# A change to a kernel

A Trainium2 kernel in raw Bass. Each change is traced through the code before it is run; then its result is given, and at the end why.

## The inputs

From the reference program:

~~~python
kernel_name = 'mk_xattn_ffn_d2_seqx_r4_24dd04'
~~~

The reference program's inputs, by name, type and shape:

~~~text
x: float32 [16, 256, 256]
ctx_1024: float32 [16, 120, 256]
fside_BxSxS2_0: float32 [16, 256, 120]
mask_BxS2_bf1: bool [16, 120]
L0_xattn_Wq: float32 [1024, 256]
L0_xattn_Wkv: float32 [2048, 256]
L0_xattn_Wout: float32 [256, 1024]
L0_xattn_b_out: float32 [256]
L0_ffn_Wg: float32 [8, 256]
L0_ffn_W1: float32 [8, 512, 256]
L0_ffn_W2: float32 [8, 256, 512]
L0_ffn_W3: float32 [8, 512, 256]
L1_xattn_Wq: float32 [256, 256]
L1_xattn_bq: float32 [256]
L1_xattn_Wk: float32 [256, 256]
L1_xattn_bk: float32 [256]
L1_xattn_Wv: float32 [256, 256]
L1_xattn_bv: float32 [256]
L1_xattn_beta_risk: float32 []
L1_xattn_beta_prio: float32 []
L1_xattn_beta_impl: float32 []
L1_ffn_weight: float32 [256, 256]
L1_ffn_aux_weight1: float32 [256, 256]
L1_ffn_aux_weight2: float32 [256, 256]
L1_ffn_bias: float32 [256]
~~~

## The kernel

This version passes the check below. Parts that the changes do not touch are left out, as marked.

~~~python
import itertools
from collections import namedtuple
from contextlib import ExitStack
import concourse.bass as bass
from concourse import mybir
ALU = mybir.AluOpType
ACT = mybir.ActivationFunctionType
AX = mybir.AxisListType
F32 = mybir.dt.float32
F32R = mybir.dt.float32r
I32 = mybir.dt.int32
U32 = mybir.dt.uint32
# ... lines 13 to 15 left out
P = 128
B, S, D = 16, 256, 256
J = 120
H, DH = 16, 64
INNER = H * DH
TT = S // P
KD = D // P
MI = INNER // P
GROUPS = 4
HG = H // GROUPS
NT = B * TT
E, CAP, HID = 8, 512, 512
QT = CAP // P
# ... lines 29 to 48 left out
class Batch4:
# ... lines 50 to 55 left out
    def real(self):
        return not isinstance(self.n, int) or 0 <= self.n < B
    def at_least(self, n):
        return not isinstance(self.n, int) or self.n >= n
def pipeline(eng, body):
    for n in range(-1, 4):
        body(Batch(0, n))
    with eng.Fori(2, (B - 2) // 2) as i:
        for c in range(2):
# ... lines 65 to 71 stand in the diff
        def ps(name):
            return ctx.enter_context(nc.psum_tensor("ap_" + name, [P, 512], F32))
        def sem(name):
            return ctx.enter_context(nc.semaphore("a_" + name))
# ... lines 76 to 86 left out
        xres = [sb(f"xres{n}", [P, TT, D]) for n in range(2)]
# ... lines 88 to 90 left out
        mask8 = sb("mask8", [P, B * J], U8)
        bias = sb("bias", [P, B, J], BF16)
        xt = [sb(f"xt{n}", [P, KD, S]) for n in range(2)]
        xth = [sb(f"xth{n}", [P, KD, S], F32R) for n in range(2)]
        xtl = [sb(f"xtl{n}", [P, KD, S], F32R) for n in range(2)]
        qt = [sb(f"qt{n}", [P, MI, S]) for n in range(2)]
# ... lines 97 to 99 left out
        negmax = [sb(f"negmax{n}", [P, 2, TT * 2]) for n in range(2)]
        den = [sb(f"den{n}", [P, 2, TT * 2]) for n in range(2)]
        rden = [sb(f"rden{n}", [P, 2, TT * 2]) for n in range(2)]
        pt = [sb(f"pt{n}", [J, 2, 2, S]) for n in range(2)]
# ... lines 104 to 110 stand in the diff
        var = [sb(f"var{n}", [P, TT]) for n in range(2)]
        rstd_x = [sb(f"rstd_b{n}", [P, TT]) for n in range(2)]
        rstd_x1 = [sb(f"rstd_second{n}", [P, TT]) for n in range(2)]
        sim_ps = [ps("sim0"), ps("sim1")]
        t_ps = [ps("t0"), ps("t1")]
# ... lines 116 to 134 left out
        x1_done, xn1_done = sem("x1_done"), sem("xn1_done")
        kinds = ("v", "k", "q", "y", "x1t", "gate")
        made = {k: sem("made_" + k) for k in kinds}
        xres_ready = sem("xres_ready")
        out = {k: x1_done if k == "y" else sem("out_" + k) for k in kinds}
        xt_hi, xt_lo = sem("xt_hi"), sem("xt_lo")
        sim_done, biased, maxed, shifted = sem("sim_done"), sem("biased"), sem("maxed"), sem("shifted")
        exped, summed, inverted, normed = sem("exped"), sem("summed"), sem("inverted"), sem("normed")
        pt_made, pt_out = sem("pt_made"), sem("pt_out")
# ... lines 144 to 150 stand in the diff
        xn1_out = xn1_dram.rearrange("(b t p) c -> b p t c", p=P, t=TT)
        JOBS = ([[("k", 0, 2), ("k", 0, 3), ("q", 1, 0)],
                 [("q", 1, 1), ("q", 1, 2), ("x1t", -2, 0)],
                 [("y", -1, 0), ("v", 1, 0)],
                 [("q", 1, 3), ("v", 1, 1), ("gate", -2, 0)]],
                [[("q", 1, 0), ("q", 1, 1)],
                 [("q", 1, 2), ("q", 1, 3), ("x1t", -2, 0)],
                 [("y", -1, 0), ("k", 1, 0)],
                 [("k", 1, 1), ("v", 1, 0), ("v", 1, 1), ("gate", -2, 0)]])
        PARTS = {"v": 2, "k": 2, "q": 4, "y": 1, "x1t": 1, "gate": 1}
        flat = [(par, g, n) for par in range(2) for g in range(GROUPS) for n in range(len(JOBS[par][g]))]
# ... lines 162 to 167 left out
        def before_last(beta, g, n):
            for at in range(flat.index((beta.par, g, n)) - 2, -2 * len(flat), -2):
                par, g0, n0 = flat[at % len(flat)]
                kind, rel, part = JOBS[par][g0][n0]
                b = beta.shift(2 * (at // len(flat)) + par - beta.par + rel)
                if b.real() and not (kind == "y" and final(b)):
                    return kind, b, part
# ... lines 175 to 180 stand in the diff
            return isinstance(b.n, int) and b.n == B - 2
        def output_at(b, bank, t):
            return sim_ps[t][:, 0:D] if final(b) else bank[:, t * D:(t + 1) * D]
        def columns(name):
            n = int(name[1])
            return slice(512 * n, 512 * n + 512) if name[0] == "v" else slice(256 * n, 256 * n + 256)
# ... lines 187 to 198 left out
        def groups(beta, g):
            late = (beta.shift(-1), g + 2) if g < 2 else (beta, g - 2)
# ... lines 201 to 205 left out
        def _(sp):
# ... lines 207 to 216 left out
            def load_context(b):
                if b.at_least(2):
                    sp.wait_ge(ctx_lo, b.turn)
                sp.dma_start(ctxt[:, :, :, :], io["ctxp"][b.turn]).then_inc(ctx_in, 16)
            def load_piece(name):
                src = {"q": io["wqt"], "k": io["wkt"], "v": io["wvt"], "o": io["wot"]}[name[0]]
                src = src[:, 4 * int(name[1]):4 * int(name[1]) + 4, :] if name[0] == "o" else src[:, int(name[1])]
                if name[0] == "o":
                    sp.wait_ge(wv_lo, int(name[1]) + 1)
# ... lines 226 to 232 stand in the diff
                load_piece(name)
            load_context(Batch(0, 0))
            load_piece("k0")
# ... lines 236 to 240 left out
            sp.dma_start(mask8[:, :], io["mask"].rearrange("(a b) j -> a (b j)", a=1).to_broadcast([P, B * J])).then_inc(mask_in, 16)
# ... lines 242 to 244 left out
            sp.dma_start(bout[:, :], io["bout"].rearrange("(a c) -> a c", a=1).to_broadcast([P, D])).then_inc(small_in, 16)
            sp.dma_start(wgt[:, :, :], io["wgt"]).then_inc(small_in, 16)
            load_piece("o0")
            load_piece("o1")
            def block_of(beta):
                c = beta.shift(2)
                if c.real() and c.at_least(2):
                    load_x(c)
                    load_rows(c)
                    if c.par == 0:
# ... lines 255 to 261 stand in the diff
                if beta.shift(1).real():
                    load_residual(beta.shift(1))
# ... lines 264 to 270 stand in the diff
                (lh, ll), (rh, rl) = lhs, rhs
                nc.tensor.matmul(out_ap, lh, rh, start=start, stop=False)
                nc.tensor.matmul(out_ap, lh, rl, start=False, stop=False)
# ... lines 274 to 277 left out
            for n in range(4):
                pe.wait_ge(w_in[PIECES[n]], 16)
                for k in range(KD):
                    last = nc.tensor.matmul((t_ps + pv_ps)[n][:, 0:256], average[:, :],
                                            raw(PIECES[n])[:, k, :], start=k == 0, stop=k == KD - 1)
                last.then_inc(mean_made, 1)
            def output(b, bank, first, last_group, tiles=range(TT)):
                pe.wait_ge(o_hi, nth(b, last_group))
                pe.wait_ge(o_lo, nth(b, last_group))
                for t in tiles:
                    rows = slice(t * P, (t + 1) * P)
                    for m in range(2 * first, 2 * last_group):
                        last = mm3(output_at(b, bank, t), (oth[:, m, rows], otl[:, m, rows]),
                                   (wo[0][:, m, :], wo[1][:, m, :]), m == 0, m == MI - 1)
                return last
            def job(beta, g, n):
                kind, rel, part = JOBS[beta.par][g][n]
                b = beta.shift(rel)
                if not b.real():
# ... lines 297 to 303 stand in the diff
                if not b.at_least(1) and kind == "v":
                    pe.wait_ge(wv_lo, part + 1)
                if kind == "v":
                    if part == 0:
                        pe.wait_ge(ctx_lo, b.turn + 1)
                    for k in range(KD):
                        cols = slice(part * 512, part * 512 + 512)
                        last = mm3(bank[0:J, :], (ctxh[:, k, p, :], ctxl[:, k, p, :]),
                                   (wv[0][:, k, cols], wv[1][:, k, cols]), k == 0, k == KD - 1)
                elif kind == "k":
                    if part == 0:
                        pe.wait_ge(ctx_lo, b.turn + 1)
                    for m in range(2):
                        mi = 2 * part + m
                        cols = slice(mi * P, mi * P + P)
                        for k in range(KD):
                            last = mm3(bank[:, m * 2 * J:(m + 1) * 2 * J], (wk[0][:, k, cols], wk[1][:, k, cols]),
                                       (ctxh[:, k, :, :].rearrange("p a j -> p (a j)"), ctxl[:, k, :, :].rearrange("p a j -> p (a j)")),
                                       k == 0, k == KD - 1)
                elif kind == "q":
                    if part == 0:
                        pe.wait_ge(xt_lo, b.n + 1)
                    for m in range(2):
                        mi = 2 * part + m
                        cols = slice(mi * P, mi * P + P)
                        for k in range(KD):
                            last = mm3(bank[:, m * S:(m + 1) * S], (wq[0][:, k, cols], wq[1][:, k, cols]),
                                       (xth[p][:, k, :], xtl[p][:, k, :]), k == 0, k == KD - 1)
                elif kind == "y":
                    if not b.at_least(1):
# ... lines 334 to 351 stand in the diff
                last.then_inc(made[kind], 1)
            def sim(b, g):
                pe.wait_ge(out["k"], 2 * (b.n - b.par) + g + 1)
# ... lines 355 to 358 left out
                for t in range(TT):
                    for hh in range(2):
                        for odd in range(2):
                            m, rows = 2 * g + hh, slice(DH * odd, DH * odd + DH)
                            at = (t * 2 + hh) * J
                            last = nc.tensor.matmul(sim_ps[odd][:, at:at + J], qt[b.par][rows, m, t * P:(t + 1) * P],
                                                    kt[rows, m, b.par, :], start=True, stop=True)
# ... lines 366 to 380 left out
            def values(b, g):
# ... lines 382 to 389 left out
                for hh in range(2):
                    for odd in range(2):
                        h = HG * g + 2 * hh + odd
                        last = nc.tensor.matmul(pv_ps[g % 2][DH * odd:DH * odd + DH, hh * S:(hh + 1) * S],
                                                v[b.par][:, h * DH:h * DH + DH], pt[g % 2][:, odd, hh, :],
                                                start=True, stop=True)
                last.then_inc(pv_done, 1)
            def last_batch(beta, g):
                bank = job_bank(beta, 2, 0)
# ... lines 399 to 405 stand in the diff
                    values(beta.shift(-1), 3)
                elif g == 2:
                    sim(beta, 2)
                    output(beta.shift(-1), bank, 2, 3, range(1))
                    transposes(beta, 0)
                    output(beta.shift(-1), bank, 3, 4, range(1))
# ... lines 412 to 418 left out
            def block_of(beta):
                for g in range(GROUPS):
# ... lines 421 to 454 left out
        def _(act):
            def lead(name):
# ... lines 457 to 460 left out
                nc.scalar.copy(piece(name, 0), raw(name)).then_inc(w_hi, 1)
            def lead_x(b):
                act.wait_ge(xt_in[b.par], 16 * (b.turn + 1))
                if b.at_least(2):
                    act.wait_ge(made["q"], 4 * (b.n - 1))
                nc.scalar.copy(xth[b.par][:, :, :], xt[b.par][:, :, :]).then_inc(xt_hi, 1)
            def lead_context(b):
                act.wait_ge(ctx_in, 16 * (b.turn + 1))
                if b.at_least(2):
                    act.wait_ge(made["v"], 2 * b.n)
                    act.wait_ge(made["k"], 2 * b.n)
                nc.scalar.copy(ctxh[:, :, :, :], ctxt[:, :, :, :]).then_inc(ctx_hi, 1)
# ... lines 473 to 478 left out
            def job(beta, g, n):
                kind, rel, part = JOBS[beta.par][g][n]
                b = beta.shift(rel)
# ... lines 482 to 488 stand in the diff
                    nc.scalar.copy(v[p][:, part * 512:part * 512 + 512], bank[0:J, :]).then_inc(out["v"], 1)
                elif kind == "k":
                    if b.at_least(2):
                        act.wait_ge(sim_done, 2 * nth(b.shift(-1), part) + 2)
                    nc.scalar.copy(kt[:, 2 * part:2 * part + 2, :, :].rearrange("p a b j -> p (a b j)"),
                                   bank[:, 0:4 * J]).then_inc(out["k"], 1)
                elif kind == "q":
                    if part == 0 and b.at_least(2):
                        act.wait_ge(sim_done, 2 * nth(b.shift(-2), GROUPS))
                    nc.scalar.copy(qt[p][:, 2 * part:2 * part + 2, :].rearrange("p a b -> p (a b)"),
                                   bank[:, :]).then_inc(out["q"], 1)
# ... lines 500 to 506 stand in the diff
                    act.wait_ge(pt_made, 2 * n + odd + 1)
                    if odd == 0 and (b.at_least(1) or g >= 2):
                        act.wait_ge(pv_done, n - 1)
                    nc.scalar.copy(pt[g % 2][:, odd, :, :].rearrange("p a b -> p (a b)"),
                                   t_ps[odd][0:J, :]).then_inc(pt_out, 1)
# ... lines 512 to 518 stand in the diff
                n = nth(b, g)
                if g == 0 and odd == 0:
                    act.wait_ge(rstd_done[0], b.n + 1)
                act.wait_ge(shifted, 2 * n + odd + 1)
# ... lines 523 to 526 left out
            def block_of(beta):
                for g in range(GROUPS):
# ... lines 529 to 560 left out
        def _(pool):
            pool.memset(average[:, :], 1.0 / D).then_inc(consts_set, 1)
            pool.memset(neghalf[:, :], -0.5).then_inc(consts_set, 1)
            pool.memset(ident[:, :], 0.0).then_inc(consts_set, 1)
# ... lines 565 to 578 left out
            def shift(b, g):
                n = nth(b, g)
                for odd in range(2):
                    pool.wait_ge(maxed, 2 * n + odd + 1)
                    ap = prob[g % 4][:, odd, :, :]
                    nc.gpsimd.tensor_tensor(ap, ap, negmax[g % 2][:, odd, :].unsqueeze(2).to_broadcast([P, TT * 2, J]),
                                            ALU.add).then_inc(shifted, 1)
# ... lines 586 to 592 left out
            def add_output_bias(b):
# ... lines 594 to 596 left out
                nc.gpsimd.tensor_tensor(xres[b.par][:, :, :], xres[b.par][:, :, :],
                                        bout[:, :].unsqueeze(1).to_broadcast([P, TT, D]), ALU.add).then_inc(xres_ready, 1)
# ... lines 599 to 624 left out
        def _(dve):
            def lower(out_ap, whole, hi, signal):
                return nc.vector.tensor_tensor(out_ap, whole, hi.bitcast(F32), ALU.subtract).then_inc(signal, 1)
            def statistics(which, b, src):
# ... lines 629 to 637 left out
                if which == 0:
                    if b.at_least(1):
                        dve.wait_ge(rstd_done[0], b.n)
                    nc.vector.tensor_scalar(var[0][:, :], mv[0][:, :, 1], float(DH), DH * EPS, ALU.mult, ALU.add).then_inc(var_done[0], 1)
                else:
                    nc.vector.tensor_scalar(var[1][:, :], mv[1][:, :, 1], EPS, None, ALU.add).then_inc(var_done[1], 1)
# ... lines 644 to 664 left out
            for j in range(3):
                nc.vector.memset(steps[:, 15, j:j + 1], 2 * j + 2).then_inc(steps_set, 1)
            nc.vector.memset(steps[:, 16, :], 1).then_inc(steps_set, 1)
            nc.vector.memset(steps[:, 17, :], 0).then_inc(steps_set, 1)
            dve.wait_ge(steps_set, 5)
            nc.vector.tensor_scalar(steps[:, 14, :], steps[:, 15, :], 2, None, ALU.logical_shift_left).then_inc(steps_set, 1)
            dve.wait_ge(steps_set, 6)
            nc.vector.tensor_scalar(steps[:, 12:14, :], steps[:, 14:16, :], 4, None, ALU.logical_shift_left).then_inc(steps_set, 1)
            dve.wait_ge(steps_set, 7)
            nc.vector.tensor_scalar(steps[:, 8:12, :], steps[:, 12:16, :], 8, None, ALU.logical_shift_left).then_inc(steps_set, 1)
            dve.wait_ge(steps_set, 8)
            nc.vector.tensor_scalar(steps[:, 1:8, :], steps[:, 9:16, :], 16, None, ALU.logical_shift_left).then_inc(steps_set, 1)
# ... lines 677 to 693 left out
            nc.vector.tensor_scalar(bias[:, :, :].rearrange("p b j -> p (b j)"), mask8[:, :], -NEG, NEG,
                                    ALU.mult, ALU.add).then_inc(bias_set, 1)
# ... lines 696 to 698 left out
            def job(beta, g, n):
                kind, rel, part = JOBS[beta.par][g][n]
                b = beta.shift(rel)
                if not b.real() or kind not in ("y", "gate"):
# ... lines 703 to 721 stand in the diff
                    dve.wait_ge(rstd_done[1], b.n + 1)
                    for t in range(TT):
                        last = nc.vector.tensor_scalar(scores[:, :, bass.ds(TT * b.n + t, 1)].rearrange("p e t -> p (e t)"),
                                                       bank[:, t * E:(t + 1) * E], rstd_x1[p][:, t:t + 1], None, ALU.mult)
                    last.then_inc(out["gate"], 1)
            def add_bias(b, g):
# ... lines 728 to 730 left out
                for odd in range(2):
# ... lines 732 to 734 left out
                    nc.vector.tensor_tensor(prob[g % 4][:, odd, :, :], sim_ps[odd][:, 0:4 * J].rearrange("p (a j) -> p a j", j=J),
                                            bias[:, bass.ds(b.n, 1), :].to_broadcast([P, 4, J]), ALU.add).then_inc(biased, 1)
# ... lines 737 to 744 left out
            def sums(b, g):
# ... lines 746 to 749 left out
                nc.vector.tensor_reduce(den[g % 2][:, :, :], prob[g % 4][:, :, :, :], AX.X, ALU.add).then_inc(summed, 1)
# ... lines 751 to 757 left out
            def last_batch(beta, g):
# ... lines 759 to 767 left out
                else:
# ... lines 769 to 776 left out
                    dve.wait_ge(xn1_stored[beta.shift(-1).par], 16 * beta.shift(-1).turn)
            def block_of(beta):
                for g in range(GROUPS):
# ... lines 780 to 786 left out
                    before = (b.shift(-1), GROUPS - 1) if g == 0 else (b, g - 1)
# ... lines 788 to 813 left out
                        rest_x(beta.shift(2))
                    if g == 3 and d.real():
                        if d.at_least(2):
# ... lines 817 to 823 stand in the diff
    RING = 4
    ROUNDS = 17
    FIRST = float(NT * P // 2)
    with ExitStack() as ctx:
        def sb(name, shape, dt=F32):
            return ctx.enter_context(nc.sbuf_tensor("r_" + name, shape, dt))
        def ps(name):
            return ctx.enter_context(nc.psum_tensor("rp_" + name, [P, 512], F32))
        def sem(name):
            return ctx.enter_context(nc.semaphore("r_" + name))
# ... lines 834 to 836 left out
        before = sb("before", [P, P], BF16)
# ... lines 838 to 854 left out
        gsum, count = sb("gsum", [P, E]), sb("count", [P, E])
# ... lines 856 to 898 left out
        ranked, onehot, gathered, found_set, spread, slots_set = late.ranked, late.onehot, late.gathered, late.found_set, late.spread, late.slots_set
        first_gathered = late.first_gathered
        folded, fold_read, bc_set = sem("folded"), sem("fold_read"), sem("bc_set")
# ... lines 902 to 908 stand in the diff
            names += [f"v{2 * i}", f"v{2 * i + 1}", f"k{i}", f"w{i}"]
        shares = [(name, n) for name in names for n in range(SHARES[name[0]])]
        ends = list(itertools.accumulate(THREES))
        FILL = [[(name, None) for name in (EARLY[n] if n < len(EARLY) else ())] + shares[ends[n] - THREES[n]:ends[n]] for n in range(len(THREES))]
        block = ctx.enter_context(nc.Block())
        @block.sync
        def _(sp):
            def load_context(i):
                if i >= 2:
                    sp.wait_ge(ctx_lo, i - 1)
                sp.dma_start(ctxt[i % 2][:, :, :, :], io["ctxp"][i]).then_inc(ctx_in[i % 2], 16)
            sp.dma_start(wq_n[:, :, :], io["wq1"]).then_inc(fold_in[0], 16)
            sp.dma_start(wk_n[:, :, :], io["wk1"]).then_inc(fold_in[0], 16)
            sp.dma_start(bq[:, :], io["bq"]).then_inc(small_in, 16)
            sp.dma_start(bk[:, :], io["bk"]).then_inc(small_in, 16)
            sp.dma_start(wv_t[:, :, :], io["wv1t"]).then_inc(wv_in, 16)
            load_context(0)
            sp.dma_start(w_t[:, :, :], io["ffwt"]).then_inc(fold_in[1], 16)
            sp.dma_start(a1_n[:, :, :], io["ffa1"]).then_inc(fold_in[1], 16)
            load_context(1)
            sp.dma_start(a2_n[:, :, :], io["ffa2"]).then_inc(a2_in, 16)
            for n in range(2):
                sp.dma_start(wraw[n][:, :, :], io["we"][n]).then_inc(expert_in, 16)
# ... lines 932 to 935 left out
        def _(pool):
            pool.memset(blocks[:, :], 1.0).then_inc(consts, 1)
            pool.wait_ge(consts, 1)
            pool.affine_select(out=blocks[:, :].rearrange("p (e t) -> p e t", e=E), in_=blocks[:, :].rearrange("p (e t) -> p e t", e=E),
                               compare_op=ALU.is_ge, fill=0.0, base=0, pattern=[[-16, E], [0, 16]], channel_multiplier=1).then_inc(consts, 1)
            pool.wait_ge(consts, 2)
            pool.affine_select(out=blocks[:, :].rearrange("p (e t) -> p e t", e=E), in_=blocks[:, :].rearrange("p (e t) -> p e t", e=E),
                               compare_op=ALU.is_ge, fill=0.0, base=15, pattern=[[16, E], [0, 16]], channel_multiplier=-1).then_inc(consts, 1)
# ... lines 944 to 961 left out
            pool.memset(before[:, :], -1.0).then_inc(consts, 1)
# ... lines 963 to 975 left out
            pool.memset(late.A[:, 3, :, :], 0.0).then_inc(consts, 1)
# ... lines 977 to 1012 left out
            beside(16)
            lower_context(6)
            beside(ROUNDS)
# ... lines 1016 to 1021 stand in the diff
                                        in_offset=bass.IndirectOffsetOnAxis(ap=slots[:, 0, q:q + 1], axis=0)).then_inc(first_gathered, 16)
        @block.tensor
        def _(pe):
# ... lines 1025 to 1097 left out
            def spread_peaks():
                pe.wait_ge(max_set, 1)
                nc.tensor.matmul(v_ps[1][:, 0:P], peak[:, 0:1].to_broadcast([P, P]), ident[:, :], start=True, stop=True).then_inc(max_all, 1)
            def fill(n):
                for name, part in FILL[n]:
                    if name == "peak":
                        spread_peaks()
                    elif name == "warm":
                        for _ in range(5):
                            nc.tensor.matmul(m_ps[:, 0:P], ident[:, :], ident[:, :], start=True, stop=True)
                    elif name[:7] == "columns":
                        fold_columns(int(name[7]))
                    elif name[:4] == "fold":
                        fold_squares(int(name[4]), [int(name[5])])
                    else:
                        {"k": second_keys, "w": second_bias, "v": second_values}[name[0]](int(name[1:]), part)
# ... lines 1114 to 1134 left out
            for n in range(ROUNDS):
                tally(n)
                fill(n)
            pe.wait_ge(limits_set, 1)
            nc.tensor.transpose(fold_ps[:, 0:P], limits[:, :].bitcast(F32), ident[:, :]).then_inc(limits_turned, 1)
            fill(ROUNDS)
# ... lines 1141 to 1144 left out
            nc.tensor.matmul(cnt_ps[0][:, :], before[:, :], split[:, :, :, :].rearrange("p e s t -> p (e s t)"),
                             start=True, stop=True).then_inc(counted, 1)
            fill(ROUNDS + 1)
            one_hots(0, fold_ps)
            pe.wait_ge(quarter_set, 5)
            pe.wait_ge(fold_read, 3)
# ... lines 1151 to 1157 stand in the diff
        @block.scalar
        def _(act):
            def lead(out_ap, whole):
                nc.scalar.copy(out_ap, whole).then_inc(weight_hi, 1)
            def lead_context(i):
# ... lines 1163 to 1167 left out
                nc.scalar.copy(ctxh[i % RING][:, :, :, :], ctxt[i % 2][:, :, :, :]).then_inc(ctx_hi, 1)
            def lead_expert(part):
                if part == 0:
                    act.wait_ge(expert_in, 32)
                e, w, cols = part // 4, part // 2 % 2, slice((part % 2) * HID, (part % 2 + 1) * HID)
                nc.scalar.copy(up_h[e][:, w, cols], wraw[e][:, w, cols]).then_inc(expert_hi, 1)
# ... lines 1174 to 1196 left out
            def read_values(b):
                act.wait_ge(v_made, b + 1)
                nc.scalar.copy(values[:, b, :], v_ps[b % 2][0:J, 0:D]).then_inc(v_read, 1)
            def read_ffn():
                act.wait_ge(folded, 4)
                nc.scalar.copy(ffn_w[:, :, :].rearrange("p a b -> p (a b)"), square_ps[2][:, :]).then_inc(fold_read, 1)
            def read(n):
                for name, part in FILL[n]:
                    if name == "fold21":
                        read_ffn()
                    elif part == SHARES.get(name[0], 0) - 1:
                        {"k": read_keys, "w": read_bias, "v": read_values}[name[0]](int(name[1:]))
            act.wait_ge(quarter_set, 1)
            for n in range(4):
                rows = slice(32 * n, 32 * n + 32)
                nc.scalar.copy(quarter[rows, 96:128], ident[rows, rows]).then_inc(quarter_set, 1)
# ... lines 1213 to 1220 left out
            nc.scalar.copy(bqb[:, :, :], bq[:, :].unsqueeze(2).to_broadcast([P, KD, P])).then_inc(bc_set, 1)
# ... lines 1222 to 1229 left out
            nc.scalar.copy(w2b[:, :, :], column_ps[:, 2:4].unsqueeze(2).to_broadcast([P, KD, P])).then_inc(bc_set, 1)
            nc.scalar.copy(u_mean[:, :], column_ps[:, 5:6]).then_inc(u_set, 1)
# ... lines 1232 to 1249 left out
            read(12)
            read(13)
            lead_context(5)
            read(14)
            lead_context(6)
            read(15)
            lead_context(7)
            read(16)
            lead_expert(4)
            read(17)
            act.wait_ge(grown_set, 1)
            nc.scalar.activation(grown[:, :, :], grown[:, :, :], ACT.Exp).then_inc(grown_set, 1)
            read(18)
# ... lines 1263 to 1268 stand in the diff
            done = [0]
            def then(ins):
                done[0] += 1
# ... lines 1272 to 1288 left out
            V.tensor_tensor(cand[:, :], flipped[:, :].to_broadcast([P, 3]), steps[:, 1, :], ALU.bitwise_xor).then_inc(cand_set, 1)
            def two_bits(n, thresholds):
                t = slice(0, thresholds)
                reach(n, thresholds)
                V.tensor_tensor(pre[:, t], cand[:, t], flips[:, n, t], ALU.bitwise_xor).then_inc(pre_set, 1)
                if n == 2:
                    V.tensor_reduce(peak[:, :], turned[:, :], AX.X, ALU.max).then_inc(max_set, 1)
                if n == 6:
                    dve.wait_ge(max_all, 1)
                    V.tensor_reduce(expert_max[:, :], v_ps[1][:, 0:P].rearrange("p (e r) -> p e r", e=E), AX.X, ALU.max).then_inc(max_set, 1)
# ... lines 1299 to 1308 left out
            dve.wait_ge(cand_set, ROUNDS + 1)
# ... lines 1310 to 1315 left out
            V.tensor_tensor(split[:, :, 0, :], scores[:, :, :], least, ALU.is_gt).then_inc(split_set, 1)
            V.tensor_tensor(split[:, :, 1, :], scores[:, :, :], least, ALU.is_equal).then_inc(split_set, 1)
            flat = "p e s t -> p (e s t)"
            dve.wait_ge(consts, VALUES)
            dve.wait_ge(counted, ROUNDS + 1)
            then(V.tensor_tensor_scan(running[:, :, :, :].rearrange(flat), keep[:, :, :, :].rearrange(flat), cnt_ps[1][:, :],
                                      0.0, ALU.mult, ALU.add))
            dve.wait_ge(counted, ROUNDS + 2)
# ... lines 1324 to 1346 left out
            def read_slots(n, bank):
                lo, hi = OF[n]
                dve.wait_ge(spread, n + 1)
                V.tensor_scalar(slots[:, lo:hi, :], bank[:, 0:QT * (hi - lo)].rearrange("p (e q) -> p e q", q=QT), FIRST, None,
                                ALU.add).then_inc(slots_set, 1)
# ... lines 1352 to 1367 left out
            V.tensor_reduce(gsum[:, :], grown[:, :, :], AX.X, ALU.add).then_inc(grown_sum, 1)
# ... lines 1369 to 1383 left out
def second_layer(nc, io, ctx, x2_dram, out_dram, ident, second, small, sems, homes, banks, ended):
    _, keys_m, keys_bias, values, ffn_w, _ = second
    SC = D ** -0.5
    def sb(name, shape, dt=F32):
        return ctx.enter_context(nc.sbuf_tensor("l_" + name, shape, dt))
# ... lines 1389 to 1392 left out
    def sem(name):
        return sems[SECOND_SEMAPHORES.index(name)]
# ... lines 1395 to 1438 left out
    def second_sync(sp):
# ... lines 1440 to 1467 left out
        for n in range(2):
            sp.wait_ge(stored[n], 16 * (B // 2))
    def second_tensor(pe):
        def transposes(which, b):
# ... lines 1472 to 1477 left out
            rows = (x2, x3)[which][b.c % 4]
# ... lines 1479 to 1483 left out
        def scores(b):
# ... lines 1485 to 1530 left out
    def second_scalar(act):
# ... lines 1532 to 1538 left out
        def xt_copy(which, b):
# ... lines 1540 to 1542 left out
            nc.scalar.copy(xt[which][:, :, :].rearrange(flat), xt_ps[which][:, :]).then_inc(xt_out[which], 1)
# ... lines 1544 to 1551 left out
        def pt_copy(b):
# ... lines 1553 to 1555 left out
            nc.scalar.copy(pt[:, :], pt_ps[0:J, 0:S]).then_inc(pt_out, 1)
# ... lines 1557 to 1573 left out
    def second_gpsimd(pool):
# ... lines 1575 to 1577 left out
        def rsqrt(n):
            rows = slice(int(not n.real()), 1 + int(n.shift(-3).real()))
            pool.wait_ge(mv_done, n.n + 1)
            nc.gpsimd.tensor_tensor(var[:, rows, :], mv[n.c % 2][:, rows, :, 1], eps[:, rows, :], ALU.add).then_inc(var_done, 1)
            pool.wait_ge(var_done, n.n + 1)
            nc.gpsimd.tensor_tensor(rstd[n.c % 4][:, rows, :], var[:, rows, :], neghalf[:, rows, :], ALU.pow).then_inc(rstd_done, 1)
        def add_keys(b):
            pool.wait_ge(sided_a, b.n + 1)
            nc.gpsimd.tensor_tensor(sided[b.c % 2][:, :, :], sided[b.c % 2][:, :, :],
                                    keys_bias[:, bass.ds(b.n, 1), :].to_broadcast([P, TT, J]), ALU.add).then_inc(sided_b, 1)
# ... lines 1588 to 1682 left out
def experts_and_second_layer(nc, io, x1_dram, xn1_dram, out_dram, ident, expert_max, expert_inv, weights, slots, xg, second, small, late):
# ... lines 1684 to 1687 left out
    with ExitStack() as ctx:
        def sb(name, shape, dt=F32):
            return ctx.enter_context(nc.sbuf_tensor("e_" + name, shape, dt))
        def ps(name):
            return ctx.enter_context(nc.psum_tensor("ep_" + name, [P, 512], F32))
        def sem(name):
            return ctx.enter_context(nc.semaphore("e_" + name))
# ... lines 1695 to 1706 left out
        t_ps = [ps("t0"), ps("t1")]
# ... lines 1708 to 1732 left out
        def _(sp):
            sp.dma_start(wg[:, :, :].rearrange("p e c -> p (e c)"), io["wg"].rearrange("(a e) c -> a (e c)", a=1).to_broadcast([P, E * D])).then_inc(small_in, 16)
            sp.dma_start(betas[:, :], io["betas"].unsqueeze(0).to_broadcast([P, 3])).then_inc(second_small_in, 16)
            sp.dma_start(bias_w[:, :], io["ffb"].unsqueeze(0).to_broadcast([P, D])).then_inc(second_small_in, 16)
            sp.dma_start(value_bias[:, :], io["bv"].rearrange("(a c) -> a c", a=1).to_broadcast([J, D])).then_inc(second_small_in, 16)
            def load(i, c):
                sp.dma_start(wraw[c][:, :, :], io["we"][2 * i + c]).then_inc(w_in[c], 16)
# ... lines 1740 to 1745 left out
        def _(pool):
            def gather(i, c):
                e = 2 * i + c
                if e == 5:
                    pool.wait_ge(late.slots_set, 3)
                for q in range(QT):
                    pool.indirect_dma_start(out=xg[c][:, q, :], out_offset=None, in_=xn1_dram,
                                            in_offset=bass.IndirectOffsetOnAxis(ap=slots[:, e, q:q + 1], axis=0)).then_inc(x_in[c], 16)
            def scatter(e):
# ... lines 1755 to 1758 left out
                for q in range(QT):
# ... lines 1760 to 1763 left out
                    pool.indirect_dma_start(out=x1_dram, out_offset=bass.IndirectOffsetOnAxis(ap=slots[:, e, q:q + 1], axis=0),
                                            in_=y[c][:, q, :], in_offset=None, compute_op=ALU.add).then_inc(added[c], 16)
# ... lines 1766 to 1790 left out
        def _(pe):
# ... lines 1792 to 1796 left out
            def turn(i, c):
                e = 2 * i + c
                if isinstance(e, int) and e == 0:
                    pe.wait_ge(late.first_gathered, 16 * QT)
# ... lines 1801 to 1827 left out
            def down(e, c):
# ... lines 1829 to 1832 left out
                if isinstance(e, int) and e == 0:
                    pe.wait_ge(late.slots_set, 3)
                for q in range(QT):
                    if not (isinstance(e, int) and e == 0) and q % 2 == 0:
                        pe.wait_ge(y_done, 2 * e - 1 + q // 2)
                    for m in range(HT):
                        rows, cols = slice(q * P, (q + 1) * P), slice(m * D, (m + 1) * D)
# ... lines 1840 to 1844 left out
            def late_one_hots():
                pe.wait_ge(late.onehot, 3)
# ... lines 1847 to 1849 left out
                last.then_inc(late.gathered, 1)
            def late_spread():
                pe.wait_ge(late.found_set, 3)
# ... lines 1853 to 1855 left out
                last.then_inc(late.spread, 1)
# ... lines 1857 to 1890 left out
        def _(act):
            def leading(i, c):
                e = 2 * i + c
                for k in range(KD):
# ... lines 1895 to 1897 left out
                    nc.scalar.copy(xgh[:, k, :], t_ps[k][:, :]).then_inc(t_hi, 1)
# ... lines 1899 to 1913 left out
            def body(i, c):
                e = 2 * i + c
                there = not (isinstance(i, int) and i == E // 2 - 1 and c == 1)
                for m in range(HT):
# ... lines 1918 to 1923 left out
                    if m == 0:
                        nc.scalar.copy(down_h[c][:, :], wraw[c][:, 2, :]).then_inc(down_hi, 1)
                    if m in (1, 2) and there and not (isinstance(e, int) and e == 0):
                        if m == 1:
                            act.wait_ge(w_in[1 - c], 16 * (i + c))
                        nc.scalar.copy(up_h[1 - c][:, m - 1, :], wraw[1 - c][:, m - 1, :]).then_inc(up_hi, 1)
# ... lines 1930 to 1932 left out
                    nc.scalar.copy(hh[c][:, m, :], hid[m % 2][:, :]).then_inc(h_hi, 1)
# ... lines 1934 to 1948 left out
        def _(dve):
            V = nc.vector
            V.tensor_scalar(negmax[:, :], expert_max[:, :], -1.0, None, ALU.mult).then_inc(signs, 1)
            V.tensor_scalar(halfinv[:, :], expert_inv[:, :], 0.5, None, ALU.mult).then_inc(signs, 1)
            def score(i, c):
                e = 2 * i + c
                if isinstance(e, int) and e == 0:
                    dve.wait_ge(late.first_gathered, 16 * QT)
# ... lines 1957 to 1966 left out
            def rest(i, c):
                e = 2 * i + c
                for k in range(KD):
                    dve.wait_ge(t_hi, 2 * e + (k + 1))
                    V.tensor_tensor(xgl[:, k, :], t_ps[k][:, :], xgh[:, k, :].bitcast(F32), ALU.subtract).then_inc(t_lo, 1)
# ... lines 1972 to 1974 left out
            def late_own_blocks():
                dve.wait_ge(late.gathered, 3)
                V.tensor_tensor(late.found[:, :, :], y_ps[0][:, 0:48].rearrange("p (e b) -> p e b", e=3), late.own[:, 0:3, :],
                                ALU.mult).then_inc(late.found_set, 1)
            def late_slots():
                dve.wait_ge(late.spread, 3)
                V.tensor_scalar(slots[:, 5:, :], y_ps[1][:, 0:3 * QT].rearrange("p (e q) -> p e q", q=QT), float(NT * P // 2), None,
                                ALU.add).then_inc(late.slots_set, 1)
            rest(0, 0)
            def body(i, c):
# ... lines 1985 to 1991 left out
                for m in range(HT):
                    dve.wait_ge(tanh_done, HT * e + (m + 1))
                    V.scalar_tensor_tensor(out=hid[m % 2][:, :], in0=hid[m % 2][:, :], scalar=1.0, in1=u_ps[m % 2][:, :],
                                           op0=ALU.add, op1=ALU.mult).then_inc(gated_done, 1)
# ... lines 1996 to 2021 left out
            V.tensor_tensor(coef[:, :], betas[:, 0:1], betas[:, 1:2], ALU.add).then_inc(betas_added, 1)
# ... lines 2023 to 2032 left out
def layout(inputs):
# ... lines 2034 to 2036 left out
    ctx = a["ctx_1024"].transpose(0, 2, 1).reshape(B, KD, P, J).transpose(0, 2, 1, 3)
# ... lines 2038 to 2049 left out
def program(nc, io, out_dram):
    x1_dram = nc.dram_tensor("x1", [B * S, D], F32, kind="Internal").ap()
    xn1_dram = nc.dram_tensor("xn1", [B * S, D], F32, kind="Internal").ap()
    with ExitStack() as ctx:
        def sb(name, shape, dt=F32):
            return ctx.enter_context(nc.sbuf_tensor(name, shape, dt))
# ... lines 2056 to 2062 stand in the diff
                  sb("second_values", [J, B, D]), sb("second_ffn", [P, KD, D]), sb("second_value_bias", [J, D]))
        with ExitStack() as of_experts:
            def ring(name, shape, dt):
                return [of_experts.enter_context(nc.sbuf_tensor(f"{name}{n}", shape, dt)) for n in range(2)]
            weights = (ring("expert_raw", [P, 3, KD * HID], F32), ring("expert_up_hi", [P, 2, KD * HID], F32R),
                       ring("expert_up_lo", [P, 2, KD * HID], F32R), ring("expert_down_hi", [P, KD * HID], F32R),
                       ring("expert_down_lo", [P, KD * HID], F32R))
            slots = of_experts.enter_context(nc.sbuf_tensor("slots", [P, E, QT], U32))
            xg = ring("tokens", [P, QT, D], F32)
            def kept(name, shape, dt):
                return of_experts.enter_context(nc.sbuf_tensor("late_" + name, shape, dt))
            late = Late(kept("low", [P, E, NT], F16), kept("high", [P, E, NT], F16), kept("values_of", [P, 32, NT], F16),
# ... lines 2075 to 2081 stand in the diff
    import concourse.bacc as bacc
    from concourse.bass_utils import run_bass_kernel_spmd
    nc = bacc.Bacc("TRN2", target_bir_lowering=False, num_devices=1)
    arrays, io = {}, {}
    for name, a in layout(inputs).items():
        a = np.ascontiguousarray(a)
        arrays[f"in_{name}"] = a
        io[name] = nc.dram_tensor(f"in_{name}", a.shape, mybir.dt.from_np(a.dtype), kind="ExternalInput").ap()
    out_dram = nc.dram_tensor("out", [B, S, D], F32, kind="ExternalOutput").ap()
    program(nc, io, out_dram)
    result = run_bass_kernel_spmd(nc, [arrays], core_ids=[0])
    return result.results[0]["out"]
~~~

## The check

Each version is built for the chip and then run in the instruction-level simulator with its race detector on. The run must end, and the outputs must be finite and agree with the reference within bounds. A version can fail by a data race, a semaphore race, a deadlock, NaN or inf, wrong values, a read of memory that it has not written, or a refusal by the build. The simulator fills memory that was never written with NaN and refuses most reads of bytes that still belong to an earlier tile.

## Change 1, to the kernel above

~~~diff
--- before.py
+++ after.py
@@ -65,7 +65,7 @@
             body(Batch(i, c))
     for n in range(B - 2, B + 2):
         body(Batch(0, n))
-def first_attention(nc, io, x1_dram, xn1_dram, ident, scores, steps, flips):
+def first_attention(nc, io, x1_dram, xn1_dram, ident, scores, steps, flips, last_rows, last_rows_stored):
     with ExitStack() as ctx:
         def sb(name, shape, dt=F32):
             return ctx.enter_context(nc.sbuf_tensor("a_" + name, shape, dt))
@@ -104,7 +104,7 @@
         oth = sb("oth", [P, MI, S], F32R)
         otl = sb("otl", [P, MI, S], F32R)
         x1 = [sb(f"x1{n}", [P, TT, D]) for n in range(2)]
-        xn1 = [sb(f"xn1{n}", [P, TT, D]) for n in range(2)]
+        xn1 = [sb("xn1", [P, TT, D]), last_rows]
         x1t = sb("x1t", [P, KD, S])
         bn = [sb(f"bn{n}", [P, TT, 6]) for n in range(2)]
         mv = [sb(f"mv{n}", [P, TT, 2]) for n in range(2)]
@@ -144,7 +144,7 @@
         pv_done, o_hi, o_lo = sem("pv_done"), sem("o_hi"), sem("o_lo")
         x1_stored = [sem(f"x1_stored{n}") for n in range(2)]
         steps_set = sem("steps_set")
-        xn1_stored = [sem(f"xn1_stored{n}") for n in range(2)]
+        xn1_stored = [sem("xn1_stored"), last_rows_stored]
         x_dram = io["x"].rearrange("b (t p) c -> b p t c", p=P)
         xt_dram = io["xt"]
         x1_out = x1_dram.rearrange("(b t p) c -> b p t c", p=P, t=TT)
@@ -175,6 +175,8 @@
             return None
         def count(kind, b, part):
             return PARTS[kind] * b.n + part + 1
+        def released(kind, b, part):
+            return TT * (b.n + 1) if kind in ("y", "x1t") else count(kind, b, part)
         def final(b):
             return isinstance(b.n, int) and b.n == B - 1
         def next_to_last(b):
@@ -226,7 +228,7 @@
                 sp.dma_start(raw(name), src).then_inc(w_in[name], 16)
             def load_residual(b):
                 if b.at_least(2):
-                    sp.wait_ge(x1_done, b.n - 1)
+                    sp.wait_ge(x1_done, TT * (b.n - 1))
                 sp.dma_start(xres[b.par][:, :, :], x_dram[b.n]).then_inc(xres_in[b.par], 16)
             load_x(Batch(0, 0))
             for name in ("q0", "q1", "q2", "q3"):
@@ -255,7 +257,7 @@
                         load_context(c)
                 b = beta.shift(-2)
                 if b.real():
-                    sp.wait_ge(x1_done, b.n + 1)
+                    sp.wait_ge(x1_done, TT * (b.n + 1))
                     sp.dma_start(x1_out[b.n], x1[b.par][:, :, :]).then_inc(x1_stored[b.par], 16)
                     sp.wait_ge(xn1_done, b.n + 1)
                     sp.dma_start(xn1_out[b.n], xn1[b.par][:, :, :]).then_inc(xn1_stored[b.par], 16)
@@ -264,7 +266,7 @@
             pipeline(sp, block_of)
             for n in range(2):
                 sp.wait_ge(x1_stored[n], 16 * (B // 2))
-                sp.wait_ge(xn1_stored[n], 16 * (B // 2))
+            sp.wait_ge(xn1_stored[0], 16 * (B // 2))
         @block.tensor
         def _(pe):
             def mm3(out_ap, lhs, rhs, start, stop):
@@ -297,7 +299,7 @@
                     return
                 before = before_last(beta, g, n)
                 if before:
-                    pe.wait_ge(out[before[0]], count(*before))
+                    pe.wait_ge(out[before[0]], released(*before))
                 bank, p = job_bank(beta, g, n), b.par
                 if not b.at_least(1) and kind in "qk":
                     pe.wait_ge(w_lo, PIECES.index(f"{kind}{part}") + 1)
@@ -334,18 +336,25 @@
                         pe.wait_ge(w_lo, len(PIECES) - 2)
                     if final(b):
                         output(b, bank, 2, 3)
-                    last = output(b, bank, 3 if final(b) else 0, GROUPS, range(1, TT) if next_to_last(b) else range(TT))
+                    if final(b):
+                        for t in range(TT):
+                            output(b, bank, 3, GROUPS, range(t, t + 1)).then_inc(made["y"], 1)
+                        return
+                    output(b, bank, 0, GROUPS, range(1, TT) if next_to_last(b) else range(TT)).then_inc(made["y"], TT)
+                    return
                 elif kind == "x1t":
-                    pe.wait_ge(x1_done, b.n + 1)
                     for t in range(TT):
+                        pe.wait_ge(x1_done, TT * b.n + t + 1 if final(b) else TT * (b.n + 1))
                         for k in range(KD):
-                            last = nc.tensor.transpose(bank[:, k * S + t * P:k * S + (t + 1) * P],
+                            last = nc.tensor.transpose((t_ps[t] if final(b) else bank)[:, k * S + t * P:k * S + (t + 1) * P],
                                                        x1[p][:, t, k * P:(k + 1) * P], ident[:, :])
+                        last.then_inc(made["x1t"], 1)
+                    return
                 else:
-                    pe.wait_ge(out["x1t"], b.n + 1)
                     if not b.at_least(1):
                         pe.wait_ge(centred, 5)
                     for t in range(TT):
+                        pe.wait_ge(out["x1t"], TT * b.n + t + 1 if final(b) else TT * (b.n + 1))
                         for k in range(KD):
                             last = nc.tensor.matmul(bank[:, t * E:(t + 1) * E], x1t[:, k, t * P:(t + 1) * P],
                                                     wgt[:, k, :], start=k == 0, stop=k == KD - 1)
@@ -399,7 +408,7 @@
                 if g == 1:
                     sim(beta, 1)
                     before = before_last(beta, 2, 0)
-                    pe.wait_ge(out[before[0]], count(*before))
+                    pe.wait_ge(out[before[0]], released(*before))
                     output(beta.shift(-1), bank, 0, 2, range(1))
                     transposes(beta.shift(-1), 3)
                     job(beta, 1, 2)
@@ -482,7 +491,8 @@
                 if not b.real() or kind in ("y", "gate"):
                     return
                 bank, p = job_bank(beta, g, n), b.par
-                act.wait_ge(made[kind], count(kind, b, part))
+                if kind != "x1t":
+                    act.wait_ge(made[kind], count(kind, b, part))
                 if kind == "v":
                     if part == 0 and b.at_least(2):
                         act.wait_ge(pv_done, nth(b.shift(-2), GROUPS))
@@ -500,7 +510,14 @@
                 elif kind == "x1t":
                     if b.at_least(1):
                         act.wait_ge(made["gate"], b.n)
-                    nc.scalar.copy(x1t[:, :, :].rearrange("p a b -> p (a b)"), bank[:, :]).then_inc(out["x1t"], 1)
+                    if final(b):
+                        for t in range(TT):
+                            rows = slice(t * P, (t + 1) * P)
+                            act.wait_ge(made["x1t"], TT * b.n + t + 1)
+                            nc.scalar.copy(x1t[:, :, rows], t_ps[t][:, :].rearrange("p (a b) -> p a b", a=KD)[:, :, rows]).then_inc(out["x1t"], 1)
+                        return
+                    act.wait_ge(made["x1t"], TT * (b.n + 1))
+                    nc.scalar.copy(x1t[:, :, :].rearrange("p a b -> p (a b)"), bank[:, :]).then_inc(out["x1t"], TT)
             def pt_copy(b, g):
                 n = nth(b, g)
                 for odd in range(2):
@@ -512,7 +529,7 @@
             def out_leading(b, g):
                 n = nth(b, g)
                 if g == 0 and b.at_least(1):
-                    act.wait_ge(made["y"], b.n)
+                    act.wait_ge(made["y"], TT * b.n)
                 act.wait_ge(pv_done, n + 1)
                 nc.scalar.copy(oth[:, 2 * g:2 * g + 2, :].rearrange("p a b -> p (a b)"), pv_ps[g % 2][:, :]).then_inc(o_hi, 1)
             def exps(b, g, odd):
@@ -703,19 +720,20 @@
                     return
                 bank, p = job_bank(beta, g, n), b.par
                 if kind == "y":
-                    dve.wait_ge(made["y"], b.n + 1)
+                    if not final(b):
+                        dve.wait_ge(made["y"], TT * (b.n + 1))
                     dve.wait_ge(xres_ready, b.n + 1)
                     if b.at_least(2):
                         dve.wait_ge(x1_stored[p], 16 * b.turn)
-                        dve.wait_ge(made["x1t"], b.n - 1)
+                        dve.wait_ge(made["x1t"], TT * (b.n - 1))
                     if final(b):
                         for t in range(TT):
-                            last = nc.vector.tensor_tensor(x1[p][:, t, :], output_at(b, bank, t), xres[p][:, t, :], ALU.add)
-                        last.then_inc(x1_done, 1)
+                            dve.wait_ge(made["y"], TT * b.n + t + 1)
+                            nc.vector.tensor_tensor(x1[p][:, t, :], output_at(b, bank, t), xres[p][:, t, :], ALU.add).then_inc(x1_done, 1)
                     else:
                         nc.vector.tensor_tensor(x1[p][:, :, :], bank[:, :].rearrange("p (t c) -> p t c", t=TT),
-                                                xres[p][:, :, :], ALU.add).then_inc(x1_done, 1)
-                    dve.wait_ge(x1_done, b.n + 1)
+                                                xres[p][:, :, :], ALU.add).then_inc(x1_done, TT)
+                    dve.wait_ge(x1_done, TT * (b.n + 1))
                     statistics(1, b, x1[p])
                 else:
                     dve.wait_ge(made["gate"], b.n + 1)
@@ -817,7 +835,7 @@
                             dve.wait_ge(xn1_stored[d.par], 16 * d.turn)
                         normal_x1(d)
             pipeline(dve, block_of)
-def route(nc, io, ident, scores, expert_max, expert_inv, second, weights, xn1_dram, slots, xg, steps, flips, late):
+def route(nc, io, ident, scores, expert_max, expert_inv, second, weights, xn1_dram, slots, xg, steps, flips, late, last_rows_stored):
     gt, keys_m, keys_bias, values, ffn_w, _ = second
     wraw, up_h, up_l, down_h, down_l = weights
     PAIRS = B // 2
@@ -902,7 +920,7 @@
         summed, meaned, parts_set, u_set = sem("summed"), sem("meaned"), sem("parts_set"), sem("u_set")
         k_made, k_read, w_made, w_read, v_made, v_read = (sem(n) for n in ("k_made", "k_read", "w_made", "w_read", "v_made", "v_read"))
         EARLY = (("warm",), ("fold00",), ("fold01",), ("columns0",), ("columns1", "peak"), ("fold10",), ("fold11",), (), (), ("fold20",), ("fold21",))
-        THREES = (0, 0, 0, 0, 0, 0, 0, 3, 3, 2, 2, 6, 6, 6, 6, 6, 4, 3, 16, 17)
+        THREES = (0, 0, 0, 0, 0, 0, 0, 5, 5, 2, 2, 6, 6, 6, 6, 6, 4, 3, 16, 10, 2, 1)
         SHARES = {"v": 2, "k": 4, "w": 2}
         names = ["v0", "v1", "v2", "v3", "k0", "w0", "k1", "w1"]
         for i in range(2, PAIRS):
@@ -1016,6 +1034,7 @@
             lower_context(7)
             pool.wait_ge(counted, ROUNDS + 1)
             lower_expert(4)
+            pool.wait_ge(last_rows_stored, 16 * (B // 2))
             pool.wait_ge(slots_set, 1)
             for q in range(QT):
                 pool.indirect_dma_start(out=xg[0][:, q, :], out_offset=None, in_=xn1_dram,
@@ -1151,7 +1170,9 @@
             spread_out(0, sum_ps)
             fill(ROUNDS + 2)
             one_hots(1, cnt_ps[0])
+            fill(ROUNDS + 3)
             spread_out(1, cnt_ps[1])
+            fill(ROUNDS + 4)
             pe.wait_ge(slots_set, 1)
             pe.wait_ge(grown_sum, 1)
             nc.tensor.matmul(sum_ps[:, 0:E], onesf[:, :], gsum[:, :], start=True, stop=True).then_inc(grown_sum, 1)
@@ -1263,6 +1284,8 @@
             for part in (5, 6, 7):
                 lead_expert(part)
             read(19)
+            read(20)
+            read(21)
         @block.vector
         def _(dve):
             V = nc.vector
@@ -2056,7 +2079,9 @@
         ident = sb("ident", [P, P])
         scores = sb("scores", [P, E, NT])
         steps, flips = sb("search_steps", [P, 18, 3], U32), sb("search_flips", [P, 17, 3], U32)
-        first_attention(nc, io, x1_dram, xn1_dram, ident, scores, steps, flips)
+        last_rows = sb("last_rows", [P, TT, D])
+        last_rows_stored = ctx.enter_context(nc.semaphore("last_rows_stored"))
+        first_attention(nc, io, x1_dram, xn1_dram, ident, scores, steps, flips, last_rows, last_rows_stored)
         expert_max, expert_inv = sb("expert_max", [P, E]), sb("expert_inv", [P, E])
         small = (sb("second_betas", [P, 3]), sb("second_coef", [P, 1]), sb("second_bias_w", [P, D]))
         second = (sb("second_fold", [P, KD, D]), sb("second_keys", [P, B * KD, J]), sb("second_bias", [P, B, J]),
@@ -2075,7 +2100,7 @@
                         kept("token_of", [P, NT], F16), kept("own", [P, 4, 16], F32), kept("quarter", [P, P + 96], F16),
                         kept("A", [P, 4, 32, NT], F16), kept("C", [P, 3, 16, NT], F16), kept("found", [P, 3, 16], F16),
                         *(of_experts.enter_context(nc.semaphore("late_" + name)) for name in Late._fields[9:]))
-            route(nc, io, ident, scores, expert_max, expert_inv, second, weights, xn1_dram, slots, xg, steps, flips, late)
+            route(nc, io, ident, scores, expert_max, expert_inv, second, weights, xn1_dram, slots, xg, steps, flips, late, last_rows_stored)
             experts_and_second_layer(nc, io, x1_dram, xn1_dram, out_dram, ident, expert_max, expert_inv, weights, slots, xg, second, small, late)
 def kernel(**inputs):
     import numpy as np
~~~

### Trace

1. The hunks, in order.
- `first_attention` takes `last_rows` and `last_rows_stored`.
- `xn1` becomes `[sb("xn1"), last_rows]`, and `xn1_stored` becomes `[sem("xn1_stored"), last_rows_stored]`.
- `released` gives TT*(n+1) for y and x1t.
- SP: the two kinds of `x1_done` wait are scaled by TT, and the closing wait on `xn1_stored[1]` goes.
- PE: job bank waits use `released`. The final y increments once per tile. Final x1t goes to `t_ps[t]`. Gate waits per tile.
- PE `last_batch`: uses `released`.
- ACT: x1t wait and copy are split for the final batch, and the `out_leading` wait is scaled.
- DVE: the final add's wait and increment are split per tile, and `made["y"]`, `made["x1t"]` and `x1_done` are scaled.
- `route`: new parameter, new `THREES`, a pool wait on `last_rows_stored`, PE fills 20 and 21, ACT reads 20 and 21.
- `program`: allocates `last_rows` and its semaphore.

2. `x1_done` (also `out["y"]`). Is each count consistent? Batch 0 adds TT=2, giving 2. Batch 7 reaches 16. Batch 14 reaches 30. Final batch 15 adds 1 twice, giving 31 and 32. SP's store waits TT*(n+1): 2, 16, 32. `load_residual(b)` waits TT*(n-1); for b=2 that is 2, meaning batch 0 has been added and `xres[0]` is free. PE x1t waits 2(n+1), or for the final batch 31 then 32. DVE waits 32 before `statistics`. Closed.

3. `made["y"]`. Normal batches add TT on the last matmul, and the final batch adds 1 after tile 0 and 1 after tile 1. DVE waits 2(n+1), or 31 and 32. `out_leading` waits TT*n before overwriting `oth`; for batch 15 that is 30, all of batch 14. For batch 14 `output(... range(1, TT) ...)` covers only tile 1, but tile 0 was issued earlier by `last_batch`, and matmuls complete in program order by the Trainium skill's TensorE page. Closed.

4. `made["x1t"]` and `out["x1t"]`. PE adds 1 per tile, so 2 per batch. ACT waits 2(n+1) for a normal batch; intermediate odd counts satisfy no wait early. DVE waits TT*(n-1) before overwriting `x1[p]`: for n=2 that is 2, batch 0's two tiles. ACT adds TT, or 1 twice. Gate waits 2(n+1), or 31 and 32. Each of these semaphores is incremented by one engine only. Closed.

5. Increments of 2 from a compute instruction. The Trainium skill's overview says compute semaphores step by 1, and `.then_inc(x1_done, TT)`, `.then_inc(out["x1t"], TT)` and `.then_inc(made["y"], TT)` step by 2. Is that a refusal? The sentence does not describe an error, and the same call takes a value argument. No printed line shows a refusal, so this stays a residual risk.

6. Bank waits. `flat` has 11+11=22 jobs. The final x1t stands at flat index 15, beta 17. Going back by twos, 13 and 11 belong to unreal batches; in beta 16, indices 9 and 7 are unreal and 5 is x1t of batch 14. The wait is 30, which ACT reaches with its batch-14 copy. Final gate (index 21): 19 and 17 are unreal, 15 is x1t of batch 15, wait 32. ACT's final copies depend on `made["x1t"]` 31 and 32 and `made["gate"]` 15, none of which depends on the final gate. No cycle. The final y (index 6, beta 16) goes back to y of batch 14 in beta 15, wait 30, reached by DVE. Closed.

7. Final x1t in `t_ps[t]`. Could ACT still be reading `t_ps` for the probabilities? `pt_copy` reads `t_ps[odd]`. PE reaches the final x1t only after `x1_done` 31; that add follows final y, which waited `o_hi` for all groups; ACT issues that copy after `pv_done`, and values consume `pt`, which ACT writes from `t_ps`. The chain orders the last `t_ps` reads before the transposes. While ACT reads `t_ps[0]`, PE writes only `t_ps[1]`, a different bank. Closed.

8. Shapes. The transposes of tile t land at columns k*256+t*128. ACT's view `"p (a b) -> p a b", a=KD` has b=256 and takes `rows` = t*128..+128 for both k, matching `x1t[:, :, rows]`, shape [128,2,128] each side. Both are fp32, and ScalarE may read PSUM. The unwritten columns are not read. Gate of tile 0 reads columns 0–127 and ACT's tile-1 copy writes 128–255, and the final gate's bank wait of 32 comes after both copies anyway. Closed.

9. Final y banks. `output_at` gives `sim_ps[t]`, so DVE's read of `sim_ps[0]` meets PE's writes only in `sim_ps[1]`. The start flag is at m==0 only and each tile has its own bank, so per-tile ordering breaks no accumulation. Closed.

10. `last_rows`. Its last store is in flight when the first block ends. Could the source be overwritten? It is allocated in `program`, outside the inner stack, so later buffers do not reuse it. DVE's reuse inside attention waits on `xn1_stored[d.par]` at 16*turn, so no two odd stores overlap; batch 15's is issued only after 112. The eight odd stores give 128.

11. Reader of `xn1_dram`. The printed readers are the indirect gathers on pool. `pool.wait_ge(last_rows_stored, 16 * (B // 2))` = 128 precedes the first, and later gathers follow on the same pool queue. Even rows are still waited by SP with `xn1_stored[0]` at 128. The full count means data landed, by the Trainium skill's DMA page. Nothing in the second block feeds that semaphore, so no deadlock. Closed.

12. `THREES`. Shares: 16 v × 2 + 8 k × 4 + 8 w × 2 = 80. Old sum: 10+30+7+16+17 = 80. New: 14+30+7+16+10+2+1 = 80, with 22 entries. PE fills 0–16, 17, 18, 19, 20, 21; ACT reads through 21. No share is lost. Closed.

13. Does advancing shares hit something not ready? New cumulative ends are 5,10,12,14,20,26,32,38,44,48,51,67,77,79,80, four ahead at most before the tail. v2 part 0 moves to fill 7 and needs context pair 1. k0 starts in fill 8, before `fold20`; w0 is in fill 10, v8 in fill 15, v10 part 0 in fill 17. ACT's `lead_context(5)` comes after read(13), and pair 1 finishes with w1 in fill 11. `lead_context(7)` after read(15) needs w3, made in fill 15. Pair 6 first appears in fill 18, as before, and pool's `lower_context(6)` follows `beside(16)`. The lines for lowering contexts 1 and 4, the key fold's reads and the k bank are left out, so a cycle or bank aliasing there cannot be judged.

14. Tail. Fill 19 holds v13 part 1, v14, v15 and k7 parts 0–2; fill 20 k7 part 3 and w7 part 0; fill 21 w7 part 1. They interleave with `one_hots(1, cnt_ps[0])` and `spread_out(1, cnt_ps[1])`, which write other named banks. ACT's read(20) takes k7 and read(21) w7, in PE's order; ACT waits nothing printed between read(19) and them. Closed on the printed lines.

15. Space. `last_rows` is 2*256*4 = 2048 bytes per partition, moved within attention and added to later phases. The later totals cannot be formed.

16. Weighing: no counter, bank or lifetime fault was found. The riskiest new access is pool's gather from `xn1_dram` after the dropped SP wait, closed by `pool.wait_ge(last_rows_stored, 16 * (B // 2))`. Remaining risks are a cycle among the unseen fold and context waits from the earlier shares, the later phases' space, and the double increments. The forecast is a pass.

Verdict before the run: it passes the check (chance of passing: 82 in 100).

### Result

The version passed the check. It also gave the right result on a Trainium2 chip.

## Why change 1 passed

A near version read memory that it had not written, or went out of bounds:

~~~text
RuntimeError: Attempt to read data for sbuf tensor second_bias (id: 81) accessed memory that's potentially conflicting with
  - a_wvlo (line 71, 
~~~

From that version to this one:

~~~diff
--- before.py
+++ after.py
@@ -1285,4 +1285,6 @@
                 lead_expert(part)
             read(19)
+            read(20)
+            read(21)
         @block.vector
         def _(dve):
~~~

The change moves the end of the second layer's weight work into two more fills. `THREES` now ends in `10, 2, 1`, so of the 80 shares PE makes shares 78 and 79 in fill 20 (k7 part 3, w7 part 0) and share 80 in fill 21 (w7 part 1). ACT copies a finished product only when its last share is listed, `elif part == SHARES.get(name[0], 0) - 1`. k7 is therefore copied by `read(20)` and w7 by `read(21)`.

The near version lacks exactly those two calls. PE computes w7, but `read_bias(7)` is never issued, so its part of `second_bias` is never written. `add_keys` later reads `keys_bias[:, bass.ds(b.n, 1), :]`. The simulator stops on that buffer and names `a_wvlo`, an attention tensor that likely held the same bytes before. k7's copy is missing too; the message does not name `second_keys`.

The rule comes from the code, and the refusal from the check: each `fill(n)` with a last share needs a matching `read(n)` on ACT. In the passing kernel before the change, `THREES` ended in 17, so fill 19 and `read(19)` covered k7 and w7. Running the near version on the chip: not run. It would likely use stale bytes.

The trace in hindsight. The forecast was right. Steps 12 and 14 decided it: 22 entries, 80 shares, and `read(20)` and `read(21)` taking k7 and w7. One false step: step 14 says "Fill 19 holds v13 part 1, v14, v15 and k7 parts 0–2". Fill 19 holds shares 68 to 77: k6 part 3, both parts of w6, v14, v15 and k7 parts 0–2; v13 part 1 is share 64, in fill 18. The pairing is unaffected. Step 16 calls the gather the riskiest access and passes over the fill and read pairing. The result settles the doubts of steps 5, 13 and 15 for this kernel: increments of 2, unseen fold and context waits, and space. Steps 13 and 14 rested partly on left-out lines, the latter for "other named banks".

To carry over. When a schedule list gains entries, expand it share by share, and check that the producing engine's new `fill(n)` calls and the copying engine's `read(n)` calls cover every index, above all the last products.
